# A change to a kernel

A Trainium2 kernel in Tile. Each change is traced through the code before it is run; then its result is given, and at the end why.

## The reference

~~~python
import numpy as np
import jax
import jax.numpy as jnp
def _softmax(x, axis=-1):
    return jax.nn.softmax(x, axis=axis)
def _gelu(x):
    return jax.nn.gelu(x, approximate=True)
def _silu(x):
    return jax.nn.silu(x)
def _sigmoid(x):
    return jax.nn.sigmoid(x)
def _layernorm(x, axis=-1, eps=1e-05):
    m = jnp.mean(x, axis=axis, keepdims=True)
    v = jnp.var(x, axis=axis, keepdims=True)
    return (x - m) / jnp.sqrt(v + eps)
def _scatter_add(tgt, idx, src, axis=0):
    return tgt.at[idx].add(src)
def _segment_sum(src, seg, n):
    return jax.ops.segment_sum(src, seg, n)
kernel_name = 'mk_prb_d1_jaxref_r4_e641d0'
def setup_inputs(seed: int=0):
    np.random.seed(seed)
    _w = jnp.asarray
    def _L0_attn_setup():
        import jax, jax.numpy as jnp
        import numpy as np
        B, S, H, NH = (1, 1024, 256, 16)
        DH = H // NH
        def _split_heads(x):
            b, s, h = x.shape
            return jnp.transpose(x.reshape(b, s, NH, DH), (0, 2, 1, 3))
        key = jax.random.key(seed)
        ks = jax.random.split(key, 9)
        sc = 0.02
        return {'queries': jax.random.normal(ks[0], (B, S, H), jnp.float32), 'keys': jax.random.normal(ks[1], (B, S, H), jnp.float32), 'values': jax.random.normal(ks[2], (B, S, H), jnp.float32), 'Wq_w': jax.random.normal(ks[3], (H, H), jnp.float32) * sc, 'Wq_b': jax.random.normal(ks[4], (H,), jnp.float32) * sc, 'Wk_w': jax.random.normal(ks[5], (H, H), jnp.float32) * sc, 'Wk_b': jax.random.normal(ks[6], (H,), jnp.float32) * sc, 'Wv_w': jax.random.normal(ks[7], (H, H), jnp.float32) * sc, 'Wv_b': jax.random.normal(ks[8], (H,), jnp.float32) * sc}
    _L0_attn_in = _L0_attn_setup()
    def _L0_ffn_setup():
        import jax, jax.numpy as jnp
        import numpy as np
        MAX_VAL = 100.0
        key = jax.random.key(seed)
        k1, k2, k3 = jax.random.split(key, 3)
        B, S, D_IN, D_OUT = (4, 2048, 256, 256)
        x = jax.random.normal(k1, (B, S, D_IN), dtype=jnp.float32)
        weights = jax.random.normal(k2, (D_OUT, D_IN), dtype=jnp.float32)
        scale = jnp.ones((D_OUT,), dtype=jnp.float32)
        bias = jax.random.normal(k3, (D_OUT,), dtype=jnp.float32)
        return {'x': x, 'weights': weights, 'scale': scale, 'bias': bias}
    _L0_ffn_in = _L0_ffn_setup()
    _d = {'L0_attn_queries': _L0_attn_in['queries'], 'L0_attn_keys': _L0_attn_in['keys'], 'L0_attn_values': _L0_attn_in['values'], 'L0_attn_Wq_w': _L0_attn_in['Wq_w'], 'L0_attn_Wq_b': _L0_attn_in['Wq_b'], 'L0_attn_Wk_w': _L0_attn_in['Wk_w'], 'L0_attn_Wk_b': _L0_attn_in['Wk_b'], 'L0_attn_Wv_w': _L0_attn_in['Wv_w'], 'L0_attn_Wv_b': _L0_attn_in['Wv_b'], 'L0_ffn_weights': _L0_ffn_in['weights'], 'L0_ffn_scale': _L0_ffn_in['scale'], 'L0_ffn_bias': _L0_ffn_in['bias']}
    _x0 = _d['L0_attn_queries']
    _d['L0_attn_queries'] = jax.random.normal(jax.random.fold_in(jax.random.key(seed), 1), (16, 1024, 256), dtype=_x0.dtype)
    del _x0
    return _d
def reference(L0_attn_queries, L0_attn_keys, L0_attn_values, L0_attn_Wq_w, L0_attn_Wq_b, L0_attn_Wk_w, L0_attn_Wk_b, L0_attn_Wv_w, L0_attn_Wv_b, L0_ffn_weights, L0_ffn_scale, L0_ffn_bias):
    def _L0_attn_ref(queries, keys, values, Wq_w, Wq_b, Wk_w, Wk_b, Wv_w, Wv_b):
        import jax, jax.numpy as jnp
        import numpy as np
        B, S, H, NH = (1, 1024, 256, 16)
        DH = H // NH
        def _split_heads(x):
            b, s, h = x.shape
            return jnp.transpose(x.reshape(b, s, NH, DH), (0, 2, 1, 3))
        q = jax.nn.relu(queries @ Wq_w.T + Wq_b)
        k = jax.nn.relu(keys @ Wk_w.T + Wk_b)
        v = jax.nn.relu(values @ Wv_w.T + Wv_b)
        qh, kh, vh = (_split_heads(q), _split_heads(k), _split_heads(v))
        score = jnp.einsum('bhsd,bhtd->bhst', qh, kh) / jnp.sqrt(jnp.float32(DH))
        attn = jax.nn.softmax(score, axis=-1)
        a = jnp.einsum('bhst,bhtd->bhsd', attn, vh)
        a = jnp.transpose(a, (0, 1, 3, 2)).reshape(q.shape[0], q.shape[1], q.shape[2])
        return a + queries
    def _L0_ffn_ref(x, weights, scale, bias):
        import jax, jax.numpy as jnp
        import numpy as np
        MAX_VAL = 100.0
        w = (weights >= 0.0).astype(x.dtype) * 2.0 - 1.0
        y = jnp.einsum('bsi,oi->bso', x, w)
        y = y * scale + bias
        y = jnp.clip(y, -MAX_VAL, MAX_VAL)
        return y
    x = L0_attn_queries
    xn = _layernorm(x, axis=-1)
    x = x + _L0_attn_ref(xn, L0_attn_keys, L0_attn_values, L0_attn_Wq_w, L0_attn_Wq_b, L0_attn_Wk_w, L0_attn_Wk_b, L0_attn_Wv_w, L0_attn_Wv_b) + _L0_ffn_ref(xn, L0_ffn_weights, L0_ffn_scale, L0_ffn_bias)
    return x
_drawn_inputs = setup_inputs
def setup_inputs(seed=0):
    import zlib
    import numpy as np
    out = dict(_drawn_inputs(seed))
    spreads = {'L0_ffn_scale': (1.0, 0.2)}
    factors = {'L0_attn_keys': 8.0,
     'L0_attn_values': 8.0,
     'L0_attn_Wq_w': 8.0,
     'L0_attn_Wq_b': 8.0,
     'L0_attn_Wk_w': 8.0,
     'L0_attn_Wk_b': 55.889,
     'L0_attn_Wv_w': 8.0,
     'L0_attn_Wv_b': 64.0}
    for name, (base, spread) in spreads.items():
        noise = np.random.default_rng([zlib.crc32(name.encode()), seed]).standard_normal(out[name].shape)
        drawn = base * np.exp(spread * noise) if base else spread * noise
        out[name] = jnp.asarray(drawn.astype(out[name].dtype))
    for name, factor in factors.items():
        out[name] = (out[name] * factor).astype(out[name].dtype)
    return out
~~~

## The kernel

This version passes the check below. Lines that stand in the diff are not repeated here, as marked.

~~~python
from contextlib import ExitStack
import concourse.bass as bass
import concourse.tile as tile
from concourse import mybir
from concourse.masks import make_identity
from concourse._compat import with_exitstack
F32 = mybir.dt.float32
F32R = mybir.dt.float32r
AF = mybir.ActivationFunctionType
ALU = mybir.AluOpType
AX = mybir.AxisListType
# ... lines 12 to 19 stand in the diff
        self._tc, self._engine = tc, engine
    def __getattr__(self, name):
        method = getattr(self._engine, name)
        def call(*args, **kwargs):
            return self._tc.keep_in_program_order(method(*args, **kwargs))
        return call
@with_exitstack
def kernel_body(
    ctx: ExitStack,
    tc: tile.TileContext,
    x_in: bass.AP,
    keysT: bass.AP,
    valuesT: bass.AP,
    wqT: bass.AP,
    bq: bass.AP,
    wkT: bass.AP,
    bk: bass.AP,
    wvT: bass.AP,
    bv: bass.AP,
    wfT: bass.AP,
    fscale: bass.AP,
    fbias: bass.AP,
    out: bass.AP,
    NB: int,
):
    nc = tc.nc
    S = 1024
    H = 256
    NH = 16
    DH = 16
    HALF = 512
    NTT = S // P
    NG = NH // 4
    NHG = NB * NG * 2
    NSTEP = NHG * NTT
    RMAX = 3 * DH
    RALL = RMAX + 2
    cp = ctx.enter_context(tc.tile_pool(name="cp", bufs=1))
    ld = ctx.enter_context(tc.tile_pool(name="ld", bufs=2))
    wk = ctx.enter_context(tc.tile_pool(name="wk", bufs=2))
    pr_ = ctx.enter_context(tc.tile_pool(name="probs", bufs=10))
    dr = ctx.enter_context(tc.tile_pool(name="dr", bufs=2, space=DRAM))
    ps = ctx.enter_context(tc.tile_pool(name="ps", bufs=3, space=PSUM))
    psm = ctx.enter_context(tc.tile_pool(name="psm", bufs=2, space=PSUM))
    psa = ctx.enter_context(tc.tile_pool(name="psa", bufs=1, space=PSUM))
    pe = InOrder(tc, nc.tensor)
    ve = InOrder(tc, nc.vector)
    ac = InOrder(tc, nc.scalar)
    sy = InOrder(tc, nc.sync)
# ... lines 69 to 79 stand in the diff
        queue.dma_start(
# ... lines 81 to 207 stand in the diff
            jj = hb * 2 + j2
            n = 0
# ... lines 210 to 221 stand in the diff
            acc,
            fsc.unsqueeze(1).to_broadcast([P, 2, H]),
            ALU.mult,
        )
    def residual(b, e, xn, y):
        xt = x_tiles[b, e]
        po.tensor_tensor(y, y, fbi.unsqueeze(1).to_broadcast([P, 4, H]), ALU.add)
        po.tensor_scalar(y, y, -100.0, 100.0, ALU.max, ALU.min)
# ... lines 230 to 256 stand in the diff
    def run_due(step):
        for k in sorted(agenda):
            if k <= step:
                for fn, args in agenda.pop(k):
# ... lines 261 to 279 stand in the diff
            bx["y"] = wk.tile([P, 4, H], F32, name="y", bufs=1)
# ... lines 281 to 318 stand in the diff
        b, g = divmod(bg, NG)
        pr, jj = divmod(t, 4)
        if t == 0 and part == 0:
            mts[hg] = wk.tile([P, 2, 2, 4, 2], F32, name="mt")
        t_q = QB[b, g]
        mp = psm.tile([P, 2, HALF], F32, name="mp")
        for par in range(2):
# ... lines 326 to 337 stand in the diff
        m1 = wk.tile([P, 16], F32, name="m1")
        ve.tensor_reduce(m1, mt.rearrange("p a c j t -> p (a c j) t"), AX.X, ALU.max)
        return m1
    def c_path(hg, m1):
        bg, e = divmod(hg, 2)
        b, g = divmod(bg, NG)
        tp = ps.tile([16, P], F32, name="ps")
        pe.transpose(tp, m1, ident)
        ch = wk.tile([16, 2, P], F32R, name="ch")
        ac.mul(ch[:, 0], tp, -1.0)
# ... lines 348 to 363 stand in the diff
        bg, e = divmod(hg, 2)
        b, g = divmod(bg, NG)
        pr, par = divmod(j, 2)
# ... lines 367 to 374 stand in the diff
        pt = pr_.tile([P, HALF], F32, name="pt")
        ac.activation(pt, sp, AF.Exp, scale=0.25)
        probs[n, j] = pt
# ... lines 378 to 384 stand in the diff
                    probs.pop((n, j)),
                    start=(t == 0),
                    stop=(t == NTT - 1),
                    tile_position=(0, j * 32),
                )
    avs = {}
    numer = {}
    rzb = {}
    def av_evac(hg):
        bg, e = divmod(hg, 2)
        if e == 0:
            avs[bg] = wk.tile([P, S], F32, name="avs")
        ac.copy(
            avs[bg][:, e * HALF : (e + 1) * HALF].rearrange("q (p jj) -> q jj p", jj=4),
            avp.rearrange("q (jj p) -> q jj p", jj=4),
        )
    def norm_gather(bg):
        b, g = divmod(bg, NG)
        m, gp = divmod(g, 2)
        a = avs.pop(bg)
        if gp == 0:
            numer[b, m] = wk.tile([P, S], F32, name="numer", bufs=1)
            rzb[b, m] = wk.tile([P, S], F32, name="rzb", bufs=1)
        nt = numer[b, m]
        z = wk.tile([P, 32], F32, name="z")
        for j in range(4):
            sy.dma_start(
                z[j * 32 : (j + 1) * 32],
# ... lines 413 to 421 stand in the diff
        ve.reciprocal(rz, zs.pop(bg))
        rd = dr.tile([4, S], F32, name="rd")
        sy.dma_start(rd.rearrange("j (q s) -> (j q) s", s=32), rz)
        rds[bg] = rd
    def norm_bcast(bg):
        b, g = divmod(bg, NG)
# ... lines 428 to 544 stand in the diff
            return
        m_unit(k, part)
        if part == 1:
            if k % NTT == NTT - 1:
# ... lines 549 to 555 stand in the diff
    def a_next(n):
        if not 0 <= n < NSTEP:
            return
        av_unit(n)
# ... lines 560 to 581 stand in the diff
                c_next()
            elif c == "D":
                run_due(dd.pop(0))
    run_due(NSTEP + 100)
    assert not agenda
_INS = [
    "L0_attn_queries",
    "L0_attn_keys",
    "L0_attn_values",
    "L0_attn_Wq_w",
    "L0_attn_Wq_b",
    "L0_attn_Wk_w",
    "L0_attn_Wk_b",
    "L0_attn_Wv_w",
    "L0_attn_Wv_b",
    "L0_ffn_weights",
    "L0_ffn_scale",
    "L0_ffn_bias",
]
_TRANSPOSED = {
    "L0_attn_keys",
    "L0_attn_values",
    "L0_attn_Wq_w",
    "L0_attn_Wk_w",
# ... lines 606 to 611 stand in the diff
        args.append(
            nc.dram_tensor(name, a.shape, mybir.dt.from_np(a.dtype), kind="ExternalInput").ap()
        )
    args.append(
        nc.dram_tensor("out_0_dram", (nb, 1024, 256), F32, kind="ExternalOutput").ap()
    )
    with tile.TileContext(nc) as tc:
        kernel_body(tc, *args, nb)
def kernel(**inputs):
    import numpy as np
    import concourse.bacc as bacc
    from concourse.bass_utils import run_bass_kernel_spmd
    nc = bacc.Bacc("TRN2", target_bir_lowering=False, num_devices=1)
    arrays = {}
    for name in _INS:
# ... lines 627 to 632 stand in the diff
    return r.results[0]["out_0_dram"]
~~~

## The check

Each version is built for the chip and then run in the instruction-level simulator with its race detector on. The run must end, and the outputs must be finite and agree with the reference within bounds. A version can fail by a data race, a semaphore race, a deadlock, NaN or inf, wrong values, a read of memory that it has not written, or a refusal by the build. The simulator fills memory that was never written with NaN and refuses most reads of bytes that still belong to an earlier tile. Tile gives a tile its slot at its first write; tiles of one tag take their slots in the order in which the code first writes them, while other ready work may be reordered; a deadlock over slots is found when the kernel is built.

## Change 1, to the kernel above

~~~diff
--- before.py
+++ after.py
@@ -12,8 +12,10 @@
 PSUM = bass.MemoryType.PSUM
 DRAM = bass.MemoryType.DRAM
 P = 128
-LEAD = 12
-PATTERN = "DSASMSMSDCSASMSMS"
+LEAD = 10
+EXTRA = 4
+PATTERN = "DSMSMSSADCSMSMSSA"
+RAMP = "DSMSMSSADCSMSMSSMA"
 AV_LAG = 1
 class InOrder:
     def __init__(self, tc, engine):
@@ -69,11 +71,20 @@
     po = InOrder(tc, nc.gpsimd)
     ident = cp.tile([P, P], F32, name="ident")
     make_identity(nc, ident)
+    pick_z = cp.tile([P, 4 * DH], F32, name="pick_z")
+    pick_n = cp.tile([P, 4 * DH], F32, name="pick_n")
+    def make_picks():
+        cols = ident.rearrange("k (j r) -> k j r", r=32)
+        for t, src in (
+            (pick_z, cols[:, :, DH : DH + 1].to_broadcast([P, 4, DH])),
+            (pick_n, cols[:, :, 0:DH]),
+        ):
+            po.tensor_copy(t.rearrange("k (j d) -> k j d", d=DH), src)
     nhalf = cp.tile([P, 4], F32, name="nhalf")
     po.memset(nhalf, -0.5)
     def column(src, name):
         t = cp.tile([P, 2], F32, name=name)
-        ac.dma_start(t, src.rearrange("(m p) -> p m", p=P))
+        sy.dma_start(t, src.rearrange("(m p) -> p m", p=P))
         return t
     def load_x(b, e, queue):
         t = ld.tile([P, 4, H], F32, name="xres", bufs=4)
@@ -81,127 +92,142 @@
             t, x_in[b, e * HALF : (e + 1) * HALF, :].rearrange("(p jj) c -> p jj c", jj=4)
         )
         return t
-    def fetch_w(src, queue, name, bufs):
-        raw = wk.tile([P, 2, H], F32, name=name, bufs=bufs)
-        queue.dma_start(raw, src.rearrange("(k p) o -> p k o", p=P))
-        return raw
-    def split_w(raw, parts):
-        ve.tensor_copy(parts[0], raw)
-        ve.tensor_tensor(parts[1], raw, parts[0].bitcast(F32), ALU.subtract)
-        return parts
-    def fetch_T(src, e, queue, raw):
+    def fetch_w(src, raw):
+        sy.dma_start(raw, src.rearrange("(k p) o -> p k o", p=P))
+    def fetch_T(src, e, raw):
+        sy.dma_start(
+            raw, src.rearrange("(k p) s -> p k s", p=P)[:, :, e * HALF : (e + 1) * HALF]
+        )
+    def split(raw, hi, lo, hi_eng, lo_eng):
         for k in range(2):
-            queue.dma_start(raw[k], src[k * P : (k + 1) * P, e * HALF : (e + 1) * HALF])
-    def split_T(raw, hi, lo, lo_eng):
-        for k in range(2):
-            ac.copy(hi[k], raw[k])
-            lo_eng.tensor_tensor(lo[k], raw[k], hi[k].bitcast(F32), ALU.subtract)
+            (hi_eng.copy if hi_eng is ac else hi_eng.tensor_copy)(hi[k], raw[:, k])
+            lo_eng.tensor_tensor(lo[k], raw[:, k], hi[k].bitcast(F32), ALU.subtract)
         return hi, lo
     def halves(t):
         return [t[:, 0], t[:, 1]]
     def spare():
         t = pr_.tile([P, HALF], F32R, name="pt")
         return t
-    def spare_w():
-        return [spare().rearrange("p (k o) -> p k o", k=2) for _ in range(2)]
     PRODS = ((0, 0), (0, 1), (1, 0))
-    def proj_T(w, xT, bias, m, dst, fast):
+    def proj_T(w, xT, bias, m, dst, engs):
         acc = ps.tile([P, HALF], F32, name="ps")
         n = 0
         for a, c in PRODS:
             for k in range(2):
                 pe.matmul(
-                        acc,
-                        w[a][:, k, m * P : (m + 1) * P],
-                        xT[c][k],
-                        start=(n == 0),
-                        stop=(n == 5),
-                    )
+                    acc,
+                    w[a][k][:, m * P : (m + 1) * P],
+                    xT[c][k],
+                    start=(n == 0),
+                    stop=(n == 5),
+                )
                 n += 1
+        hi_eng, lo_eng = engs
         q32 = wk.tile([P, HALF], F32, name="q32")
         ac.activation(q32, acc, AF.Relu, bias=bias[:, m : m + 1])
-        if fast:
+        if hi_eng is ac:
             ac.activation(dst[:, 0], acc, AF.Relu, bias=bias[:, m : m + 1])
-            ve.tensor_tensor(dst[:, 1], q32, dst[:, 0].bitcast(F32), ALU.subtract)
+        elif hi_eng is ve:
+            ve.tensor_scalar(dst[:, 0], acc, bias[:, m : m + 1], 0.0, ALU.add, ALU.max)
         else:
-            po.tensor_copy(dst[:, 0], q32)
-            po.tensor_tensor(dst[:, 1], q32, dst[:, 0].bitcast(F32), ALU.subtract)
+            hi_eng.tensor_copy(dst[:, 0], q32)
+        lo_eng.tensor_tensor(dst[:, 1], q32, dst[:, 0].bitcast(F32), ALU.subtract)
     SEG_Q = (0, 1, 0)
     SEG_K = (0, 0, 1)
-    KB = cp.tile([P, NH // 2, 2, S], F32R, name="KB")
+    KB = cp.tile([P, 2, 2, 2, 2, 2, HALF], F32R, name="KB")
     V = cp.tile([P, NTT, NH, DH + 1], F32, name="V")
     avp = psa.tile([P, HALF], F32, name="avp")
-    QBS = [cp.tile([P, 2, S], F32R, name=f"QB{i}") for i in range(3)]
-    k_hl = dr.tile([2, H, S], F32, name="k_hl", bufs=1)
+    QBS = [cp.tile([P, 2, 2, HALF], F32R, name=f"QB{i}") for i in range(3)]
+    k_hl = dr.tile([2, 2, H, HALF], F32, name="k_hl", bufs=1)
     x_tiles = {}
-    def k_proj(e, m, fast=False):
-        kk = wk.tile([P, 2, HALF], F32R, name="qsp")
-        proj_T(WkT, kT[e], bkc, m, kk, fast)
+    def k_proj(e, m, engs=(po, po), stored=(0, 1)):
+        kk = wk.tile([P, 2, HALF], F32R, name="qsp", bufs=3)
+        proj_T(WkT, kT[e], bkc, m, kk, engs)
+        for h in stored:
+            hl_store(k_hl[:, e], kk, m, h)
+        return kk
+    def hl_store(dst, src, m, h):
+        r0 = m * P + h * 64
         sy.dma_start(
-            k_hl[:, m * P : (m + 1) * P, e * HALF : (e + 1) * HALF].rearrange("l p s -> p l s"),
-            kk.bitcast(F32),
-        )
-    def kb_load(m):
+            dst[:, r0 : r0 + 64].rearrange("l p s -> p l s"),
+            src[h * 64 : (h + 1) * 64].bitcast(F32),
+        )
+    def expand(dst, src, g, halves_, seg_of):
         for par in range(2):
+            r0 = g * 64 + par * 32
             for seg in range(3):
+                r = par * 64 + seg * DH
                 sy.dma_start(
-                    KB[
-                        par * 64 + seg * DH : par * 64 + (seg + 1) * DH,
-                        m * 4 : m * 4 + 4,
-                        par,
-                    ].bitcast(F32),
-                    k_hl[SEG_K[seg], m * P : (m + 1) * P].rearrange(
-                        "(hp par d) s -> par d hp s", par=2, d=DH
-                    )[par],
+                    dst(r, par).bitcast(F32),
+                    src[seg_of[seg], halves_, r0 : r0 + 32].rearrange(
+                        "e (d pr) s -> d e (pr s)", pr=2
+                    ),
                 )
-    def zero_rows(m):
-        for hp in range(m * 4, m * 4 + 4):
+    def kb_load(g, e0=0, e1=2):
+        def dst(r, par):
+            return KB[r : r + DH, par, g // 2, e0:e1, g % 2].rearrange(
+                "d e pr s -> d e (pr s)"
+            )
+        expand(dst, k_hl, g, slice(e0, e1), SEG_K)
+    def zero_rows(g):
+        for e in range(2):
             for par in range(2):
-                po.memset(KB[64 - par * 64 : 128 - par * 64, hp, par].bitcast(F32), 0.0)
-    def fill_pads():
-        ones = wk.tile([DH, S], F32, name="avs")
-        zeros = wk.tile([DH, S], F32, name="y", bufs=1)
-        po.memset(ones, 1.0)
-        po.memset(zeros, 0.0)
+                po.memset(
+                    KB[64 - par * 64 : 128 - par * 64, par, g // 2, e, g % 2].bitcast(F32), 0.0
+                )
+    def pad_tile(value):
+        t = pr_.tile([DH, HALF], F32, name="pt")
+        po.memset(t, value)
+        return t
+    def pad_keys(ones):
         for par in range(2):
-            r = par * 64 + RMAX
             sy.dma_start(
-                KB[r : r + DH, :, par].bitcast(F32),
-                ones.unsqueeze(1).to_broadcast([DH, NH // 2, S]),
+                KB[par * 64 + RMAX : (par + 1) * 64, par]
+                .rearrange("r m e g pr s -> r (m e g pr) s")
+                .bitcast(F32),
+                ones.unsqueeze(1).to_broadcast([DH, 16, HALF]),
             )
-            for qb in QBS:
-                sy.dma_start(
-                    qb[r : r + DH].bitcast(F32), zeros.unsqueeze(1).to_broadcast([DH, 2, S])
-                )
-    def ln_stats(b, e):
-        xt = x_tiles[b, e]
-        st = wk.tile([P, 4, 6], F32, name="bnst")
+    def pad_queries(i, zeros):
+        for par in range(2):
+            sy.dma_start(
+                QBS[i][par * 64 + RMAX : (par + 1) * 64]
+                .rearrange("r e pr s -> r (e pr) s")
+                .bitcast(F32),
+                zeros.unsqueeze(1).to_broadcast([DH, 4, HALF]),
+            )
+    def ln_stats(b, e, jj):
+        bx = boxes.setdefault((b, e), {})
+        if jj == 0:
+            bx["st"] = wk.tile([P, 4, 6], F32, name="bnst")
+        ve.bn_stats(bx["st"][:, jj], x_tiles[b, e][:, jj])
+    def ln_scale(b, e):
+        bx = boxes[b, e]
         mv = wk.tile([P, 4, 2], F32, name="bnmv")
         for jj in range(4):
-            ve.bn_stats(st[:, jj], xt[:, jj])
-        for jj in range(4):
-            ve.bn_aggr(mv[:, jj], st[:, jj])
+            ve.bn_aggr(mv[:, jj], bx["st"][:, jj])
         vpe = wk.tile([P, 4], F32, name="vpe")
         po.tensor_scalar(vpe, mv[:, :, 1], 1e-5, None, ALU.add)
         rs = wk.tile([P, 4], F32, name="rs")
         po.tensor_tensor(rs, vpe, nhalf, ALU.pow)
-        return mv, rs
-    def ln_apply(b, e, mv, rs, fast):
+        bx["ln"] = mv, rs
+    def ln_apply(b, e, mv, rs, eng):
         xt = x_tiles[b, e]
         xn = wk.tile([P, 4, H], F32, name="xn")
         for jj in range(4):
-            (ve if fast else po).tensor_scalar(
+            eng.tensor_scalar(
                 xn[:, jj], xt[:, jj], mv[:, jj, 0:1], rs[:, jj : jj + 1], ALU.subtract, ALU.mult
             )
         return xn
-    def transposed(xn, xT, k):
+    def transposed(xn, xT, k, lo_eng):
         tp = ps.tile([P, HALF], F32, name="ps")
         for jj in range(4):
-            pe.transpose(
-                    tp[:, jj * P : (jj + 1) * P], xn[:, jj, k * P : (k + 1) * P], ident
-                )
+            pe.transpose(tp[:, jj * P : (jj + 1) * P], xn[:, jj, k * P : (k + 1) * P], ident)
         ac.copy(xT[:, 0, k], tp)
-        ve.tensor_tensor(xT[:, 1, k], tp, xT[:, 0, k].bitcast(F32), ALU.subtract)
+        src = tp
+        if lo_eng is po:
+            src = wk.tile([P, HALF], F32, name="q32")
+            ac.copy(src, tp)
+        lo_eng.tensor_tensor(xT[:, 1, k], src, xT[:, 0, k].bitcast(F32), ALU.subtract)
     def ffn(xT, y, hb):
         acc = ps.tile([P, 2, H], F32, name="ps")
         for j2 in range(2):
@@ -210,12 +236,12 @@
             for c in range(2):
                 for k in range(2):
                     pe.matmul(
-                            acc[:, j2],
-                            xT[:, c, k, jj * P : (jj + 1) * P],
-                            WfT[:, k],
-                            start=(n == 0),
-                            stop=(n == 3),
-                        )
+                        acc[:, j2],
+                        xT[:, c, k, jj * P : (jj + 1) * P],
+                        WfT[:, k],
+                        start=(n == 0),
+                        stop=(n == 3),
+                    )
                     n += 1
         ve.tensor_tensor(
             y[:, hb * 2 : hb * 2 + 2],
@@ -230,27 +256,12 @@
         po.tensor_tensor(xt, xt, xn, ALU.add)
         po.tensor_tensor(xt, xt, y, ALU.add)
     q_hl = {}
-    def q_store(b, e, m, qsp):
-        if b not in q_hl:
-            q_hl[b] = dr.tile([2, H, S], F32, name="q_hl")
-        sy.dma_start(
-            q_hl[b][:, m * P : (m + 1) * P, e * HALF : (e + 1) * HALF].rearrange("l p s -> p l s"),
-            qsp.bitcast(F32),
-        )
     QB = {}
-    def qb_load(b, g, e0, e1):
-        if (b, g) not in QB:
-            QB[b, g] = QBS[(b * NG + g) % 3]
-        t = QB[b, g]
-        c0, c1 = e0 * HALF, e1 * HALF
-        for par in range(2):
-            for seg in range(3):
-                sy.dma_start(
-                    t[par * 64 + seg * DH : par * 64 + (seg + 1) * DH, :, c0:c1].bitcast(F32),
-                    q_hl[b][SEG_Q[seg], g * 64 : (g + 1) * 64, c0:c1].rearrange(
-                        "(pr par d) s -> par d pr s", par=2, d=DH
-                    )[par],
-                )
+    def qb_load(b, g, e0=0, e1=2):
+        QB[b, g] = QBS[(b * NG + g) % 3]
+        def dst(r, par):
+            return QB[b, g][r : r + DH, e0:e1].rearrange("d e pr s -> d e (pr s)")
+        expand(dst, q_hl[b], g, slice(e0, e1), SEG_Q)
     agenda = {}
     def at(step, fn, *args):
         agenda.setdefault(step, []).append((fn, args))
@@ -261,19 +272,31 @@
                     fn(*args)
     boxes = {}
     def st_stats(b, e):
-        boxes[b, e] = {"ln": ln_stats(b, e)}
-    def st_apply(b, e, fast=False):
+        for jj in range(4):
+            ln_stats(b, e, jj)
+        ln_scale(b, e)
+    def st_apply(b, e, eng=po):
         bx = boxes[b, e]
-        bx["xn"] = ln_apply(b, e, *bx["ln"], fast)
+        bx["xn"] = ln_apply(b, e, *bx["ln"], eng)
         bx["xT"] = wk.tile([P, 2, 2, HALF], F32R, name="xT")
-    def st_trans(b, e, k):
-        transposed(boxes[b, e]["xn"], boxes[b, e]["xT"], k)
-    def st_proj(b, e, m, fast=False):
+    def st_trans(b, e, k, lo_eng=ve):
+        transposed(boxes[b, e]["xn"], boxes[b, e]["xT"], k, lo_eng)
+    def st_proj(b, e, m, engs=(po, po), stored=(0, 1)):
         xT = boxes[b, e]["xT"]
-        qsp = wk.tile([P, 2, HALF], F32R, name="qsp")
+        qsp = wk.tile([P, 2, HALF], F32R, name="qsp", bufs=3)
         parts = [[xT[:, c, k] for k in range(2)] for c in range(2)]
-        proj_T(WqT, parts, bqc, m, qsp, fast)
-        q_store(b, e, m, qsp)
+        proj_T(WqT, parts, bqc, m, qsp, engs)
+        if b not in q_hl:
+            q_hl[b] = dr.tile([2, 2, H, HALF], F32, name="q_hl")
+        if engs == (po, po):
+            sy.dma_start(
+                q_hl[b][:, e, m * P : (m + 1) * P].rearrange("l p s -> p l s"),
+                qsp.bitcast(F32),
+            )
+        else:
+            for h in stored:
+                hl_store(q_hl[b][:, e], qsp, m, h)
+        return qsp
     def st_ffn(b, e, hb):
         bx = boxes[b, e]
         if hb == 0:
@@ -281,38 +304,35 @@
         ffn(bx["xT"], bx["y"], hb)
     def st_res(b, e):
         residual(b, e, boxes[b, e]["xn"], boxes[b, e]["y"])
-    def v_split(e):
-        parts = QBS[1 + e].rearrange("p a (k s) -> p a k s", k=2)
-        vT.append(split_T(v_raw[e], halves(parts[:, 0]), halves(parts[:, 1]), ve))
-    vT = []
-    def vprep(e):
+    v32s = {}
+    def vprep(e, hb):
         vt = vT[e]
-        for hb in range(2):
-            acc = ps.tile([P, 2, H], F32, name="ps")
-            for j2 in range(2):
-                tt = hb * 2 + j2
-                n = 0
-                for c, a in PRODS:
-                    for k in range(2):
-                        pe.matmul(
-                                acc[:, j2],
-                                vt[c][k][:, tt * P : (tt + 1) * P],
-                                WvT[a][:, k],
-                                start=(n == 0),
-                                stop=(n == 5),
-                            )
-                        n += 1
-            v32 = wk.tile([P, 2, H], F32, name="q32")
-            ac.copy(v32, acc)
-            po.tensor_tensor(v32, v32, bvr.unsqueeze(1).to_broadcast([P, 2, H]), ALU.add)
-            t0 = e * 4 + hb * 2
-            po.tensor_scalar(
-                V[:, t0 : t0 + 2, :, 0:DH],
-                v32.rearrange("p t (h d) -> p t h d", d=DH),
-                0.0,
-                None,
-                ALU.max,
-            )
+        acc = ps.tile([P, 2, H], F32, name="ps")
+        for j2 in range(2):
+            tt = hb * 2 + j2
+            n = 0
+            for c, a in PRODS:
+                for k in range(2):
+                    pe.matmul(
+                        acc[:, j2],
+                        vt[c][k][:, tt * P : (tt + 1) * P],
+                        WvT[a][k],
+                        start=(n == 0),
+                        stop=(n == 5),
+                    )
+                    n += 1
+        v32 = wk.tile([P, 2, H], F32, name="q32")
+        ac.copy(v32, acc)
+        po.tensor_tensor(v32, v32, bvr.unsqueeze(1).to_broadcast([P, 2, H]), ALU.add)
+        t0 = e * 4 + hb * 2
+        v32s[t0] = v32
+    def vrelu(e, hb):
+        t0 = e * 4 + hb * 2
+        ac.activation(
+            V[:, t0 : t0 + 2, :, 0:DH],
+            v32s.pop(t0).rearrange("p t (h d) -> p t h d", d=DH),
+            AF.Relu,
+        )
     def m_unit(nm, part):
         hg, t = divmod(nm, NTT)
         bg, e = divmod(hg, 2)
@@ -326,12 +346,12 @@
             r0 = par * 64
             pe.matmul(
                     mp[:, par],
-                    t_q[r0 : r0 + RMAX, pr, e * HALF + jj * P : e * HALF + (jj + 1) * P],
-                    KB[r0 : r0 + RMAX, g * 2 + pr, par, part * HALF : (part + 1) * HALF],
+                    t_q[r0 : r0 + RMAX, e, pr, jj * P : (jj + 1) * P],
+                    KB[r0 : r0 + RMAX, par, g // 2, part, g % 2, pr],
                     start=True,
                     stop=True,
                 )
-        ve.tensor_reduce(mts[hg][:, pr, :, jj, part], mp, AX.X, ALU.max)
+        ve.tensor_reduce(mts[hg][:, :, pr, jj, part], mp, AX.X, ALU.max)
     mts = {}
     def row_max(hg):
         mt = mts.pop(hg)
@@ -348,16 +368,15 @@
         ve.scalar_tensor_tensor(
             ch[:, 1], tp, -1.0, ch[:, 0].bitcast(F32), ALU.mult, ALU.subtract
         )
-        cd = dr.tile([2, 4, HALF], F32, name="cd")
-        sy.dma_start(cd.rearrange("l j (jj p) -> (j jj) l p", p=P), ch.bitcast(F32))
-        t_q = QB[b, g]
         for par in range(2):
-            sy.dma_start(
-                t_q[par * 64 + RMAX : par * 64 + RALL, :, e * HALF : (e + 1) * HALF].bitcast(
-                    F32
-                ),
-                cd.rearrange("l (pr par) s -> par l pr s", par=2)[par],
-            )
+            for part in range(2):
+                row = par * 64 + RMAX + part
+                sy.dma_start(
+                    QB[b, g][row : row + 1, e]
+                    .rearrange("o pr (jj p) -> o (pr jj) p", p=P)
+                    .bitcast(F32),
+                    ch[par * 8 : (par + 1) * 8, part].bitcast(F32),
+                )
     probs = {}
     def s_unit(n, j):
         hg, t = divmod(n, NTT)
@@ -367,8 +386,8 @@
         sp = ps.tile([P, HALF], F32, name="ps")
         pe.matmul(
                 sp,
-                KB[:, g * 2 + pr, par, t * P : (t + 1) * P],
-                QB[b, g][:, pr, e * HALF : (e + 1) * HALF],
+                KB[:, par, g // 2, t // 4, g % 2, pr, (t % 4) * P : (t % 4 + 1) * P],
+                QB[b, g][:, e, pr],
                 start=True,
                 stop=True,
             )
@@ -378,7 +397,7 @@
     def av_unit(n):
         hg, t = divmod(n, NTT)
         g = (hg // 2) % NG
-        for j in range(4):
+        for j in reversed(range(4)):
             pe.matmul(
                     avp[j * 32 : j * 32 + DH + 1],
                     V[:, t, g * 4 + j, :],
@@ -413,9 +432,8 @@
                 a[j * 32 + DH : j * 32 + DH + 1].rearrange("o (q s) -> o q s", s=32),
             )
         for j in range(4):
-            sy.dma_start(
-                nt[gp * 64 + j * DH : gp * 64 + (j + 1) * DH], a[j * 32 : j * 32 + DH]
-            )
+            r = gp * 64 + j * DH
+            sy.dma_start(nt[r : r + DH], a[j * 32 : j * 32 + DH])
         zs[bg] = z
     def norm_recip(bg):
         rz = wk.tile([P, 32], F32, name="rz")
@@ -428,117 +446,169 @@
         m, gp = divmod(g, 2)
         zt, rd = rzb[b, m], rds.pop(bg)
         for j in range(4):
-            sy.dma_start(
-                zt[gp * 64 + j * DH : gp * 64 + (j + 1) * DH],
-                rd[j : j + 1, :].to_broadcast([DH, S]),
-            )
-    def norm_finish(b, m):
-        nt, zt = numer.pop((b, m)), rzb.pop((b, m))
-        xt = x_tiles.pop((b, m)).rearrange("p jj c -> p (jj c)")
-        po.tensor_tensor(nt, nt, zt, ALU.mult)
-        po.tensor_tensor(nt, nt, xt, ALU.add)
-        sy.dma_start(
-            out[b, m * HALF : (m + 1) * HALF, :].rearrange("(p jj) c -> p (jj c)", jj=4), nt
-        )
+            r = gp * 64 + j * DH
+            sy.dma_start(zt[r : r + DH], rd[j : j + 1].to_broadcast([DH, S]))
+    def norm_finish(b, m, r0, r1):
+        nt, zt, xt = numer[b, m], rzb[b, m], x_tiles[b, m].rearrange("p jj c -> p (jj c)")
+        rows = slice(r0, r1)
+        po.tensor_tensor(nt[rows], nt[rows], zt[rows], ALU.mult)
+        po.tensor_tensor(nt[rows], nt[rows], xt[rows], ALU.add)
+        sy.dma_start(out_rows(b, m)[rows], nt[rows])
+    def out_rows(b, m):
+        return out[b, m * HALF : (m + 1) * HALF, :].rearrange("(p jj) c -> p (jj c)", jj=4)
     def normalize(n, bg):
         b, g = divmod(bg, NG)
         at(n + 1, norm_gather, bg)
         at(n + 4, norm_recip, bg)
         at(n + 6, norm_bcast, bg)
-        if g % 2 == 1:
-            at(n + 9, norm_finish, b, g // 2)
+        if bg == NB * NG - 2:
+            at(n + 9, norm_finish, b, g // 2, 0, 64)
+        elif g % 2 == 1:
+            at(n + 9, norm_finish, b, g // 2, 0, P)
+    def last_half(bg, e):
+        b, g = divmod(bg, NG)
+        m = g // 2
+        nt, zt, xt = numer[b, m], rzb[b, m], x_tiles[b, m].rearrange("p jj c -> p (jj c)")
+        zp = ps.tile([P, HALF], F32, name="ps")
+        np_ = ps.tile([P, HALF], F32, name="ps")
+        a = avs[bg][:, e * HALF : (e + 1) * HALF]
+        pe.matmul(zp[64:P], pick_z, a, start=True, stop=True)
+        pe.matmul(np_[64:P], pick_n, a, start=True, stop=True)
+        for c0, eng in ((0, po), (H, ve)):
+            cols = slice(e * HALF + c0, e * HALF + c0 + H)
+            y, z, x = nt[64:P, cols], zt[64:P, cols], xt[64:P, cols]
+            ve.reciprocal(z, zp[64:P, c0 : c0 + H])
+            ve.tensor_tensor(y, np_[64:P, c0 : c0 + H], z, ALU.mult)
+            eng.tensor_tensor(y, y, x, ALU.add)
+            sy.dma_start(out_rows(b, m)[64:P, cols], y)
     zs, rds = {}, {}
     ve.memset(avp, 1.0)
-    zero_rows(0)
-    x_tiles[0, 0] = load_x(0, 0, sy)
-    wk_raw = fetch_w(wkT, ac, "q32", 2)
+    def pair(name, bufs=2, dtype=F32):
+        t = wk.tile([P, 2, HALF], dtype, name=name, bufs=bufs)
+        return t
     k_raw = []
     for e in range(2):
-        raw = wk.tile([P, 2, HALF], F32, name="xn")
-        k_raw.append(halves(raw))
-    fetch_T(keysT, 0, sy, k_raw[0])
+        raw = ld.tile([P, 2, HALF], F32, name="xres", bufs=4)
+        k_raw.append(raw)
+    x_tiles[0, 0] = load_x(0, 0, sy)
+    wk_raw = wk.tile([P, 2, H], F32, name="q32")
+    wq_raw = wk.tile([P, 2, H], F32, name="q32")
+    fetch_w(wkT, wk_raw)
+    fetch_T(keysT, 0, k_raw[0])
     bkc = column(bk, "bkc")
+    fetch_w(wqT, wq_raw)
     bqc = column(bq, "bqc")
-    fetch_T(keysT, 1, sy, k_raw[1])
-    wq_raw = fetch_w(wqT, ac, "q32", 2)
-    x_tiles[0, 1] = load_x(0, 1, ac)
-    v_raw = []
-    for name in ("numer", "rzb"):
-        raw = wk.tile([P, 2, HALF], F32, name=name, bufs=1)
-        v_raw.append(halves(raw))
-    fetch_T(valuesT, 0, ac, v_raw[0])
-    wv_raw = fetch_w(wvT, ac, "y", 1)
-    fetch_T(valuesT, 1, ac, v_raw[1])
+    fetch_T(keysT, 1, k_raw[1])
+    v_raw = [pair("numer", 1), pair("rzb", 1)]
+    fetch_T(valuesT, 0, v_raw[0])
+    wv_raw = wk.tile([P, 2, H], F32, name="avs")
+    fetch_w(wvT, wv_raw)
+    x_tiles[0, 1] = load_x(0, 1, sy)
+    wk_parts = wk.tile([P, 2, 2, H], F32R, name="y", bufs=1)
+    wv_parts = wk.tile([P, 2, 2, H], F32R, name="avs")
+    wq_parts = cp.tile([P, 2, 2, H], F32R, name="WqT")
+    bvr = cp.tile([P, H], F32, name="bvr")
+    def parts_of(t):
+        return halves(t[:, 0]), halves(t[:, 1])
+    ones, zeros = pad_tile(1.0), pad_tile(0.0)
+    vT = []
+    def v_split(e, hi_eng, lo_eng):
+        vT.append(
+            split(v_raw[e], [spare(), spare()], [spare(), spare()], hi_eng, lo_eng)
+        )
+    st_stats(0, 0)
+    WkT = split(wk_raw, *parts_of(wk_parts), ac, ve)
+    kT = [split(k_raw[0], *parts_of(QBS[2]), ac, ve)]
+    st_apply(0, 0, ve)
+    WqT = split(wq_raw, *parts_of(wq_parts), ac, ve)
+    kk0 = k_proj(0, 0, (ac, ve), (0,))
+    sy.dma_start(bvr, bv.unsqueeze(0).to_broadcast([P, H]))
+    fetch_T(valuesT, 1, v_raw[1])
+    st_trans(0, 0, 0)
+    st_trans(0, 0, 1)
+    kT.append(split(k_raw[1], *parts_of(QBS[1]), ac, ve))
+    WvT = split(wv_raw, *parts_of(wv_parts), po, po)
+    v_split(0, ac, po)
+    for jj in range(4):
+        ln_stats(0, 1, jj)
+    qsp0 = st_proj(0, 0, 0, (ac, ve), (0,))
+    kb_load(0, 0, 1)
+    kk1 = k_proj(1, 0, (ac, ve), (0,))
+    qb_load(0, 0, 0, 1)
+    kb_load(0, 1, 2)
+    hl_store(k_hl[:, 0], kk0, 0, 1)
+    hl_store(k_hl[:, 1], kk1, 0, 1)
+    hl_store(q_hl[0][:, 0], qsp0, 0, 1)
+    ln_scale(0, 1)
+    st_apply(0, 1, ve)
+    vprep(0, 0)
+    v_split(1, ac, po)
+    st_trans(0, 1, 0, ve)
+    st_trans(0, 1, 1, ve)
+    vprep(0, 1)
+    po.memset(V[:, :, :, DH : DH + 1], 1.0)
     fsc = cp.tile([P, H], F32, name="fsc")
     fbi = cp.tile([P, H], F32, name="fbi")
-    bvr = cp.tile([P, H], F32, name="bvr")
-    ac.dma_start(bvr, bv.unsqueeze(0).to_broadcast([P, H]))
-    WkT = split_w(wk_raw, spare_w())
-    kT = [split_T(k_raw[0], [spare(), spare()], [spare(), spare()], ve)]
-    st_stats(0, 0)
-    zero_rows(1)
-    po.memset(V[:, :, :, DH : DH + 1], 1.0)
-    kT.append(split_T(k_raw[1], [spare(), spare()], [spare(), spare()], ve))
-    k_proj(0, 0, True)
-    st_apply(0, 0, True)
-    k_proj(1, 0, True)
-    kb_load(0)
-    WqT = split_w(wq_raw, [cp.tile([P, 2, H], F32R, name=f"WqT{a}") for a in range(2)])
-    st_trans(0, 0, 0)
-    st_trans(0, 0, 1)
-    st_stats(0, 1)
-    st_proj(0, 0, 0, True)
-    qb_load(0, 0, 0, 1)
-    st_apply(0, 1, True)
-    v_split(0)
-    st_trans(0, 1, 0)
-    st_trans(0, 1, 1)
-    wv_parts = wk.tile([P, 2, 2, H], F32R, name="avs")
-    WvT = split_w(wv_raw, halves(wv_parts))
-    st_proj(0, 1, 0, True)
-    qb_load(0, 0, 1, 2)
-    v_split(1)
-    vprep(0)
-    vprep(1)
     WfT = cp.tile([P, 2, H], F32R, name="WfT")
-    def late_loads():
-        wf_raw = wk.tile([P, 2, H], F32, name="q32")
-        sy.dma_start(wf_raw, wfT.rearrange("(k p) o -> p k o", p=P))
-        wf_s = wk.tile([P, 2, H], F32, name="q32")
-        ve.tensor_scalar(wf_s, wf_raw, 0.0, 2.0, ALU.is_ge, ALU.mult)
-        ve.tensor_scalar(WfT, wf_s, -1.0, None, ALU.add)
+    wf = []
+    def ffn_loads():
+        raw = wk.tile([P, 2, H], F32, name="avs")
+        fetch_w(wfT, raw)
+        wf.append(raw)
         for t, src in ((fsc, fscale), (fbi, fbias)):
             sy.dma_start(t, src.unsqueeze(0).to_broadcast([P, H]))
+    def ffn_signs():
+        w = wf[0]
+        po.tensor_scalar(w, w, 0.0, 2.0, ALU.is_ge, ALU.mult)
+        po.tensor_scalar(WfT, w, -1.0, None, ALU.add)
     L0 = -LEAD
-    at(L0 + 2, k_proj, 0, 1)
-    at(L0 + 3, fill_pads)
-    at(L0 + 4, k_proj, 1, 1)
-    at(L0 + 5, kb_load, 1)
-    at(1, late_loads)
-    at(3, st_proj, 0, 0, 1)
-    at(5, st_proj, 0, 1, 1)
-    at(7, st_ffn, 0, 0, 0)
-    at(9, st_ffn, 0, 0, 1)
-    at(10, st_res, 0, 0)
+    at(L0, vrelu, 0, 0)
+    at(L0 + 1, st_proj, 0, 1, 0, (ac, po))
+    at(L0 + 1, kb_load, 1)
+    at(L0 + 1, vrelu, 0, 1)
+    at(L0 + 2, qb_load, 0, 0, 1, 2)
+    at(L0 + 2, zero_rows, 0)
+    at(L0 + 3, pad_keys, ones)
+    at(L0 + 3, pad_queries, 0, zeros)
+    at(L0 + 4, ffn_loads)
+    at(L0 + 5, zero_rows, 1)
+    at(0, pad_queries, 1, zeros)
+    at(0, pad_queries, 2, zeros)
+    at(1, vrelu, 1, 0)
+    at(2, vrelu, 1, 1)
+    at(3, k_proj, 0, 1)
+    at(4, kb_load, 2)
+    at(5, kb_load, 3)
+    at(6, st_proj, 0, 0, 1)
+    at(8, st_proj, 0, 1, 1)
+    at(-1, ffn_signs)
+    at(10, st_ffn, 0, 0, 0)
+    at(12, st_ffn, 0, 0, 1)
+    at(13, st_res, 0, 0)
+    at(14, zero_rows, 2)
     at(16, st_ffn, 0, 1, 0)
     at(18, st_ffn, 0, 1, 1)
     at(19, st_res, 0, 1)
+    at(20, zero_rows, 3)
+    at(30, make_picks)
     def fetch_x(b, e):
         x_tiles[b, e] = load_x(b, e, sy)
     def begin_batch(b):
         n0 = (b - 1) * 64
         for e in range(2):
-            n = n0 + (9 if b == 1 else 4) + (16 if b == 1 else 18) * e
-            at(n, fetch_x, b, e)
-            at(n + 3, st_stats, b, e)
-            at(n + 4, st_apply, b, e)
-            at(n + 8, st_trans, b, e, 0)
-            at(n + 9, st_trans, b, e, 1)
-            at(n + 11, st_proj, b, e, 0)
-            at(n + 13, st_proj, b, e, 1)
-            at(n + 15, st_ffn, b, e, 0)
-            at(n + 17, st_ffn, b, e, 1)
-            at(n + 18, st_res, b, e)
+            n = n0 + (11 if b == 1 else 4) + (16 if b == 1 else 18) * e
+            at(n - 2, fetch_x, b, e)
+            for jj in range(4):
+                at(n + 2 + jj, ln_stats, b, e, jj)
+            at(n + 6, ln_scale, b, e)
+            at(n + 6, st_apply, b, e)
+            at(n + 11, st_trans, b, e, 0)
+            at(n + 12, st_trans, b, e, 1)
+            at(n + 14, st_proj, b, e, 0)
+            at(n + 16, st_proj, b, e, 1)
+            at(n + 18, st_ffn, b, e, 0)
+            at(n + 20, st_ffn, b, e, 1)
+            at(n + 21, st_res, b, e)
     pend = {}
     def m_next(k, part):
         if k >= NSTEP:
@@ -549,7 +619,7 @@
                 pend[k // NTT] = row_max(k // NTT)
             nxt = k // 16 + 1
             if k % 16 == 11 and nxt < NB * NG:
-                qb_load(nxt // NG, nxt % NG, 0, 2)
+                qb_load(nxt // NG, nxt % NG)
     def c_next():
         for hg in list(pend):
             c_path(hg, pend.pop(hg))
@@ -560,22 +630,36 @@
         if n % NTT == NTT - 1:
             hg = n // NTT
             av_evac(hg)
-            if hg % 2 == 1:
+            if hg >= NHG - 2:
+                at(n + 1, last_half, hg // 2, hg % 2)
+            elif hg % 2 == 1:
                 normalize(n, hg // 2)
-    for n0 in range(-LEAD, NSTEP + AV_LAG, 2):
-        if 0 <= n0 < NSTEP - 64 and n0 % 64 == 0:
+    units = iter([(k, part) for k in range(NSTEP) for part in range(2)])
+    def m_token():
+        unit = next(units, None)
+        if unit:
+            m_next(*unit)
+    for k in range(LEAD):
+        run_due(k - LEAD)
+        m_token()
+        c_next()
+        m_token()
+    k_proj(1, 1, (ac, po))
+    vprep(1, 0)
+    vprep(1, 1)
+    for n0 in range(0, NSTEP + AV_LAG, 2):
+        if n0 < NSTEP - 64 and n0 % 64 == 0:
             begin_batch(n0 // 64 + 1)
-        ms = [(n0 + LEAD + i // 2, i % 2) for i in range(4)]
-        ss = [(n0 + i // 4, i % 4) for i in range(8)]
+        ss = [(n0 + i // 4, 3 - i % 4) for i in range(8)]
         aa = [n0 - AV_LAG, n0 + 1 - AV_LAG]
         dd = [n0, n0 + 1]
-        for c in PATTERN:
+        for c in RAMP if n0 < 2 * EXTRA else PATTERN:
             if c == "S":
                 n, j = ss.pop(0)
-                if 0 <= n < NSTEP:
+                if n < NSTEP:
                     s_unit(n, j)
             elif c == "M":
-                m_next(*ms.pop(0))
+                m_token()
             elif c == "A":
                 a_next(aa.pop(0))
             elif c == "C":
@@ -606,6 +690,12 @@
     "L0_attn_Wv_w",
     "L0_ffn_weights",
 }
+_PERMUTED = {
+    "L0_attn_Wq_w": (4, 1, 2, 2, 16),
+    "L0_attn_Wq_b": (4, 1, 2, 2, 16),
+    "L0_attn_Wk_w": (4, 1, 2, 2, 16),
+    "L0_attn_Wk_b": (4, 1, 2, 2, 16),
+}
 def build(nc, arrays, nb):
     args = []
     for name, a in arrays.items():
@@ -627,6 +717,10 @@
         a = np.asarray(inputs[name])
         if name in _TRANSPOSED:
             a = a.reshape(a.shape[-2:]).T
+        if name in _PERMUTED:
+            r = a.reshape(a.shape[:-1] + _PERMUTED[name])
+            r = np.moveaxis(r, (-2, -1, -4, -3), (-4, -3, -2, -1))
+            a = r.reshape(a.shape)
         arrays[f"in_{name}_dram"] = np.ascontiguousarray(a)
     build(nc, arrays, arrays["in_L0_attn_queries_dram"].shape[0])
     r = run_bass_kernel_spmd(nc, [arrays], core_ids=[0])
~~~

### Trace

1. Hunks in order.
- Constants: `LEAD` 10, `EXTRA`, new `PATTERN` and `RAMP`.
- `pick_z`, `pick_n`; `column` moves to the sync queue.
- Fetch and split helpers; `proj_T` takes engines; `KB` becomes [P,2,2,2,2,2,512]; `QBS` becomes [P,2,2,512]; `k_hl`/`q_hl` become [2,2,H,HALF]; `qsp` gets 3 buffers; `hl_store`, `expand`, `zero_rows(g)`, `pad_keys`, `pad_queries`.
- Layer norm is split up; `transposed` takes an engine; matmul re-indenting; `q_store` goes.
- `vprep`/`vrelu` are separated and `v32s` holds tag `q32`.
- `m_unit`, `c_path`, `s_unit`, `av_unit` are re-indexed.
- `norm_finish` takes rows; `last_half` is new; the prologue and agenda are rewritten.
- The main loop uses a token iterator; `_PERMUTED` reorders the Wq/Wk outputs on the host.

2. Host permutation. The last axis becomes (g 4, 1, pr 2, par 2, d 16). `np.moveaxis` sends par to -4, d to -3, the 1 to -2 and pr to -1, so row = g*64 + par*32 + d*2 + pr. `expand` uses `r0 = g * 64 + par * 32` and `"e (d pr) s -> d e (pr s)"`. These agree. Weights are transposed first, so the last axis is the output, and the biases get the same order. The heads in `s_unit` use `pr, par = divmod(j, 2)`, which matches.

3. Partial stores. `k_proj(0, 0, (ac, ve), (0,))` stores rows 0..63 of e=0, and `kb_load(0, 0, 1)` reads rows 0..63. `kk1` does the same for e=1 before `kb_load(0, 1, 2)`. `hl_store(..., 0, 1)` writes rows 64..127 before `kb_load, 1`. Q rows of g=1, e=1 come from `st_proj(0,1,0)` at -9. Tag `qsp` holds kk0, qsp0 and kk1, three in three slots, and a fourth comes only after all their stores. It closes.

4. Row maxima. `mts[hg][:, :, pr, jj, part]` receives [P,2] over par; `m1` is therefore (par, pr, jj). `ch[par * 8 : (par + 1) * 8, part]` is [8,128], sent to [1,8,128] at row par*64+48+part. The z gather that survives the change already pairs [32,32] with [1,32,32], so the leading 1 is accepted. The hi part goes to row 48 and the lo part to 49, both against the ones of `pad_keys`. Correct.

5. Space, in bytes per partition.
- cp: ident and picks 1024, small 96, KB 65536, V 8704, QBS 24576, WqT 4096, three rows 3072, WfT 2048: 109152.
- ld: 16384.
- wk: q32 4096, qsp 12288, y 4096, avs 8192, numer and rzb 8192, xn 8192, xT 16384, ch 2048, small 1280: 64768.
- probs: 20480.
- Total 210784 against about 212992 (208 KiB, which the Trainium skill's SBUF page gives as usable). It fits, leaving about 2 KiB. PSUM: 3 + 4 + 1 = 8 banks.

6. Slots of `pt`. ones, zeros, four spares for `v_split(0)` and four for `v_split(1)` make 10. The first probability tile needs one of these ten slots released; ones has its last reader in `pad_keys` at -7. The last readers of zeros are `at(0, pad_queries, 1, zeros)` and `at(0, pad_queries, 2, zeros)`, run by the first `D`, ahead of the first `S`. The spares end with `vprep(1, 1)`, before the loop. There is no cycle.

7. Slots of `q32`: `vprep(0,0)` and `(0,1)` hold both. `vrelu(0,0)` at -10 frees one before `st_proj(0,1,0)` at -9. `vprep(1,0)` and `(1,1)` hold both until `vrelu` at 1 and 2; the next user is `k_proj` at 3. Tag `avs`: wv_raw, wv_parts, FFN raw, then evac at n=7, after `vprep(1,1)`. Tag `y`: wk_parts is last read by `k_proj` at 3, the next y is at 10. No deadlock here.

8. Lifetime of the key staging, since `QBS` tiles are fixed tiles without slot protection. `kT = [split(k_raw[0], *parts_of(QBS[2]), ac, ve)]` puts keys for e=0 into all 128 partitions of QBS[2]: hi in `[:,0]`, lo in `[:,1]`. `kT.append(split(k_raw[1], *parts_of(QBS[1]), ac, ve))` puts e=1 into QBS[1]. Who reads them last?
- e=1: `k_proj(1, 1, (ac, po))` stands before the main loop, so it precedes the step-0 pad of QBS[1] and `qb_load(0,1)` at unit (11,1). Safe.
- e=0: `at(3, k_proj, 0, 1)` reads `kT[0][c][k]`, i.e. QBS[2], at step 3.

9. Does anything write QBS[2] between? `at(0, pad_queries, 2, zeros)` writes `QBS[i][par * 64 + RMAX : (par + 1) * 64]` with i=2, RMAX=48: partitions 48..63 and 112..127, over all [2,2,512]. That covers hi and lo and both k blocks. At n0=0 the first `D` runs `run_due(0)`, which issues it. The step-3 `k_proj` is traced afterwards, in the n0=2 iteration at its second `D`, so Tile orders it after the DMA as a read of the zeroed bytes. Nothing rewrites kT[0] in between.

10. Effect: in `proj_T` the contraction runs over 256 channels; 32 of them now multiply zeros, in all six products. K rows 128..255 (groups 2 and 3, heads 8..15) for key positions 0..511 lose one eighth of their sum. Keys have spread 8 and Wk 0.16, so a K entry spreads near 20 and the lost part near 7. Scores sum 16 such products times 0.25 and the softmax is sharp, so many rows change their winning key. `m_unit` reads the same wrong KB, so the subtracted maximum is consistent and exp stays bounded: finite, but wrong for half the heads. The scheduler cannot move the reader ahead of the write, since the dependency follows program order.

11. Remaining places. M units of hg 0 read only rows 0..47 and 64..111, so pads at -7 are in time; `c_path(0)` runs at k=8, after `pad_queries(0)` at k=3. Group 1 scores at n=16 need `zero_rows(1)` at -5; groups 2 and 3 have theirs at 14 and 20, before n=32 and 48. RAMP has 5 M tokens: unit (15,1) is token 31, reached at n0=4, and its c comes before n=8.

12. `last_half`: `pick_z` picks row j*32+16, `pick_n` rows j*32..+15, K=128, output partitions 64..127. Unused rows of `avp` hold 1.0 from the memset, so no NaN enters. Each vector op has at most one PSUM input, and gpsimd touches only SBUF. It closes.

13. Weighing. No build fault, deadlock or race was found, and unwritten memory is not read. The one fault is certain on every schedule: the zero pad of QBS[2] at step 0 precedes the step-3 projection that still uses it as key storage. The forecast is finite wrong values in batch outputs of heads 8..15.

Verdict before the run: it gives wrong values (chance of passing: 4 in 100).

### Result

The version gave wrong values.

~~~text
output 0 (16, 1024, 256): relative error 3.179e-01 (under 2e-2 is asked for); farthest at (15, 633, 163): 105.97491455078125 for 14.924703598022461
~~~

## Trying a fix

Steps 8 to 10 already found this fault. The worst element, (15, 633, 163), lies in head 9, one of the affected heads, and 3.179e-01 exceeds 2e-2. The repair must run `k_proj, 0, 1` before `pad_queries, 2`; delaying the pad would instead hold `zeros` in tag `pt`.

~~~diff
--- before.py
+++ after.py
@@ -577,5 +577,5 @@
     at(1, vrelu, 1, 0)
     at(2, vrelu, 1, 1)
-    at(3, k_proj, 0, 1)
+    at(-1, k_proj, 0, 1)
     at(4, kb_load, 2)
     at(5, kb_load, 3)
~~~

At step -1 the projection reads all of QBS[2] before either step-0 pad is traced, so the pad waits for it. Its `q32` tile comes after `vrelu(0, 1)` at -9 and before `vprep(1, 0)` takes one, so no slot cycle forms; step 0 would have formed one. Its `qsp` tile is stored at once, and `kb_load` at 4 and 5 still follows. No space is added. A second numerical fault hidden behind the first is the remaining risk, and looks small. Chance of passing: 91 in 100.

The patched version passed the check.

The run confirms that `at(-1, k_proj, 0, 1)` gives correct outputs; it does not show the patched version on a chip. The patch cures the fault, since the projection now reads the keys before the pad. It gives up the projection's place at step 3 beside the main loop's score work. Moving the pad behind step 3 with its own zeros tile is another possible mend.

## Why change 1 failed

The deciding rule is the code's own order. Tile orders a read after an earlier traced write of the same tile, so this was no race but a correctly ordered read of overwritten data. In the version before the change the keys sat in `spare()` tiles, outside `QBS`, and a tile of tag `pt` keeps its slot until its last use. A chip would execute the same ordered program of the failing version and give wrong values too (not run).

The trace in hindsight. The forecast was right. Steps 8 and 9 decided it, and both hold.

Step 10 is false in its count: "32 of them now multiply zeros" and "lose one eighth". The pad covers 32 partitions in each of two k blocks, so 64 of 256 channels, one quarter. Its "lost part near 7" becomes about 10, from 8 times 0.16 times the square root of 64.

The space total of 210784 in step 5 recounts correctly. The failing version was built and ran to its end, which bears out for the simulator that the slots of steps 6 and 7 do not deadlock. The patched version moves one user of `q32` and `qsp`, and it passed too.

To carry over. When a change parks staging data in a tile that also has another use, list every later write that overlaps the parked bytes, pads included, and compare its place in program order with the last read of the parked data. Tile will order such a clobber faithfully rather than report it.
